# A change to a kernel

A Trainium2 kernel in Tile for eight cores. Each change is traced through the code before it is run; then its result is given, and at the end why.

## The inputs

From the reference program:

~~~python
kernel_name = 'mk_adaln_d2_jaxref_r4_4881b5'
~~~

The reference program's inputs, by name, type and shape, before any split over the cores:

~~~text
L0_attn_query: bfloat16 [4, 1024, 256]
L0_attn_Wq: bfloat16 [256, 256]
L0_attn_bq: bfloat16 [256]
L0_attn_Wk: bfloat16 [256, 256]
L0_attn_bk: bfloat16 [256]
L0_attn_Wv: bfloat16 [256, 256]
L0_attn_bv: bfloat16 [256]
L0_attn_Wo: bfloat16 [256, 256]
L0_attn_bo: bfloat16 [256]
L0_attn_conv_w: bfloat16 [16, 16, 3]
L0_attn_conv_b: bfloat16 [16]
L0_ffn_W_fc: bfloat16 [1024, 256]
L0_ffn_W_proj: bfloat16 [256, 1024]
L0_c: bfloat16 [4, 256]
L0_wmod: bfloat16 [256, 1536]
L1_attn_Wq: bfloat16 [256, 256]
L1_attn_bq: bfloat16 [256]
L1_attn_Wk: bfloat16 [256, 256]
L1_attn_bk: bfloat16 [256]
L1_attn_Wv: bfloat16 [256, 256]
L1_attn_bv: bfloat16 [256]
L1_attn_Wu: bfloat16 [256, 256]
L1_attn_bu: bfloat16 [256]
L1_attn_Wo: bfloat16 [256, 256]
L1_attn_bo: bfloat16 [256]
L1_attn_scale: bfloat16 [256]
L1_ffn_Wg: bfloat16 [256, 8]
L1_ffn_W1: bfloat16 [8, 256, 512]
L1_ffn_W2: bfloat16 [8, 256, 512]
L1_ffn_W3: bfloat16 [8, 512, 256]
L1_c: bfloat16 [4, 256]
L1_wmod: bfloat16 [256, 1536]
~~~

## The kernel

This version passes the check below. Parts that the changes do not touch are left out, as marked.

~~~python
import numpy as np
from concourse import mybir
import concourse.bass as bass
from concourse.masks import make_identity
F32 = mybir.dt.float32
F16 = mybir.dt.float16
BF = mybir.dt.bfloat16
FR = mybir.dt.float32r
A = mybir.ActivationFunctionType
O = mybir.AluOpType
AX = mybir.AxisListType.X
THETA = None
def _spike_count(y):
    mem, s = 0.0, 0
    for _ in range(5):
        r = 1.0 if mem > 1.0 else 0.0
        mem = 0.9 * mem + y - r
        s += mem > 1.0
    return s
def _thresholds():
    th = []
    for j in range(1, 6):
        lo, hi = 0.0, 4.0
        for _ in range(80):
            mid = 0.5 * (lo + hi)
            if _spike_count(mid) >= j:
                hi = mid
            else:
                lo = mid
        th.append(lo)
    return th
def input_shard_spec():
    b = ("core_a", "core_b")
    return {
        "L0_attn_query": (b, None, None),
        "L0_c": (b, None),
        "L1_c": (b, None),
        "L0_attn_conv_w": ("hbm", None, None),
    }
def kernel(tc, ins, outs):
    nc = tc.nc
    out = outs[0]
    pe, act, dve, pool, sp = nc.tensor, nc.scalar, nc.vector, nc.gpsimd, nc.sync
    pid = nc.partition_id()
    hf = pid % 2
# ... lines 46 to 49 left out
    with (
        tc.sbuf_pool(name="const", bufs=1) as cp,
        tc.sbuf_pool(name="main", bufs=1) as mp,
        tc.sbuf_pool(name="work", bufs=2) as wp,
    ):
        _body(tc, nc, ins, outs[0], pid, hf, flag_dram, cp, mp, wp)
def _body(tc, nc, ins, out, pid, hf, flag_dram, cp, mp, wp):
    pe, act, dve, pool, sp = nc.tensor, nc.scalar, nc.vector, nc.gpsimd, nc.sync
    x_in = ins["L0_attn_query"]
    orecv = cp.tile([128, 8, 512], BF, name="orecv")
    srecv = cp.tile([128, 8, 256], BF, name="srecv")
    yrecv = [cp.tile([128, 8, 512], BF, name="yrecv%d" % i) for i in range(2)]
    kcm = tc.sbuf_pool(name="attk", bufs=1)
    kp = kcm.__enter__()
    scm = tc.sbuf_pool(name="stage0", bufs=1)
    s0 = scm.__enter__()
    xt = mp.tile([128, 8, 256], BF, name="xt")
    sp.dma_start(out=xt[:, 0:4, :], in_=x_in[0, bass.ds(hf * 512, 512), :].rearrange("(j p) e -> p j e", p=128))
    sp.dma_start(out=xt[:, 4:8, :], in_=x_in[0, bass.ds(512 - hf * 512, 512), :].rearrange("(j p) e -> p j e", p=128))
    def load(name, shape, src, eng=sp, dtype=BF, pool_=cp):
        t = pool_.tile(shape, dtype, name=name)
        eng.dma_start(out=t[:], in_=src)
        return t
    def stash(dst, src, eng=sp):
        eng.dma_start(out=dst, in_=src)
        return dst
    def part(t, lo_, a):
        return lambda f: t[:].rearrange("p r f -> p (r f)")[:, lo_ : lo_ + a * f].rearrange("p (a f) -> p a f", a=a)
    c0 = load("c0", [128, 2], ins["L0_c"][0].rearrange("(a p) -> p a", p=128), act)
    wm0a = stash(part(orecv, 0, 2)(512), ins["L0_wmod"][:, 0:512].rearrange("(a p) f -> p a f", p=128), act)
    wk = load("wk", [128, 2, 256], ins["L0_attn_Wk"][:, :].rearrange("(a p) f -> p a f", p=128), act, pool_=s0)
    wq = load("wq", [128, 2, 256], ins["L0_attn_Wq"][:, :].rearrange("(a p) f -> p a f", p=128), act, pool_=s0)
    cw = load("cw", [16, 8, 3], ins["L0_attn_conv_w"][:, :, :].rearrange("o h t -> h o t"))
    flg = cp.tile([128, 4], F32, name="flg")
    sp.dma_start(out=flg[:], in_=flag_dram[bass.ds(pid, 1), :].broadcast_to([128, 4]))
    bk0 = load("bk0", [128, 2], ins["L0_attn_bk"][:].rearrange("(a p) -> p a", p=128))
    bq0 = load("bq0", [128, 2], ins["L0_attn_bq"][:].rearrange("(a p) -> p a", p=128))
    wv = s0.tile([128, 2, 256], BF, name="wv")
    bv0 = cp.tile([128, 2], BF, name="bv0")
    for i in range(2):
        rows = bass.ds(hf * 128 if i == 0 else 128 - hf * 128, 128)
        sp.dma_start(out=wv[:, i, :], in_=ins["L0_attn_Wv"][rows, :])
        sp.dma_start(out=bv0[:, i : i + 1], in_=ins["L0_attn_bv"][rows].rearrange("(p a) -> p a", a=1))
    wm0b = stash(part(orecv, 1024, 2)(1024), ins["L0_wmod"][:, 512:1536].rearrange("(a p) f -> p a f", p=128))
    bo0 = load("bo0", [1, 256], ins["L0_attn_bo"][:].rearrange("(a p) -> a p", a=1))
    wo = cp.tile([128, 2, 256], BF, name="wo")
    wo_src = ins["L0_attn_Wo"]
    sp.dma_start(out=wo[:, :, 0:128], in_=wo_src[:, bass.ds(hf * 128, 128)].rearrange("(a p) f -> p a f", p=128))
    sp.dma_start(out=wo[:, :, 128:256], in_=wo_src[:, bass.ds(128 - hf * 128, 128)].rearrange("(a p) f -> p a f", p=128))
    wfc = stash(part(yrecv[0], 0, 8)(256), ins["L0_ffn_W_fc"][:, :].rearrange("(a p) f -> p a f", p=128))
    wpj = stash(part(yrecv[0], 2048, 2)(1024), ins["L0_ffn_W_proj"][:, :].rearrange("(a p) f -> p a f", p=128))
    c1 = load("c1", [128, 2], ins["L1_c"][0].rearrange("(a p) -> p a", p=128))
    bq1 = load("bq1", [128, 2], ins["L1_attn_bq"][:].rearrange("(a p) -> p a", p=128))
    bk1 = load("bk1", [128, 2], ins["L1_attn_bk"][:].rearrange("(a p) -> p a", p=128))
    sc1 = load("sc1", [128, 2], ins["L1_attn_scale"][:].rearrange("(a p) -> p a", p=128))
    bvu1 = cp.tile([1, 512], BF, name="bvu1")
    sp.dma_start(out=bvu1[:, 0:256], in_=ins["L1_attn_bv"][:].rearrange("(a p) -> a p", a=1))
    sp.dma_start(out=bvu1[:, 256:512], in_=ins["L1_attn_bu"][:].rearrange("(a p) -> a p", a=1))
    bo1 = load("bo1", [1, 256], ins["L1_attn_bo"][:].rearrange("(a p) -> a p", a=1))
    wg = load("wg", [128, 2, 8], ins["L1_ffn_Wg"][:, :].rearrange("(a p) f -> p a f", p=128))
    mw1 = cp.tile([128, 8, 2, 512], BF, name="mw1")
    mw2 = cp.tile([128, 8, 2, 512], BF, name="mw2")
    for h in range(2):
        e = slice(4 * h, 4 * h + 4)
        sp.dma_start(out=mw1[:, e], in_=ins["L1_ffn_W1"][e].rearrange("x (a p) f -> p x a f", p=128))
        sp.dma_start(out=mw2[:, e], in_=ins["L1_ffn_W2"][e].rearrange("x (a p) f -> p x a f", p=128))
    QT = kp.tile([128, 2, 1024], FR, name="QT")
    Kp = kp.tile([128, 2, 2, 514], F32, name="Kp")
    V = kp.tile([128, 8, 8, 17], F16, name="V")
    xT = s0.tile([128, 2, 1024], BF, name="xT")
    rbc = s0.tile([128, 1024], F32, name="rbc")
    wt = cp.tile([128, 2, 24], F32, name="wt")
    wfcT = cp.tile([128, 2, 1024], BF, name="wfcT")
    wpjT = cp.tile([128, 8, 256], BF, name="wpjT")
    woTg = cp.tile([128, 2, 256], F16, name="woTg")
    l1T = {n: cp.tile([128, 2, 256], BF, name="l1T" + n) for n in ("Wq", "Wk")}
    l1vuT = cp.tile([128, 2, 512], BF, name="l1vuT")
    l1oT = cp.tile([128, 2, 256], F16, name="l1oT")
    sched = tc.manual_schedule()
    sched.__enter__()
    id32 = cp.tile([128, 128], F32, name="id32")
    id16 = cp.tile([128, 128], F16, name="id16")
    idb = cp.tile([128, 128], BF, name="idb")
    make_identity(nc, id32[:])
    dve.tensor_copy(idb[:], id32[:])
    dve.tensor_copy(id16[:], id32[:])
    phalf = cp.tile([128, 8], F32, name="phalf")
    pool.memset(phalf[:], -0.5)
    sel = cp.tile([16, 256], BF, name="sel")
    pool.memset(sel[:], 1.0)
    pool.affine_select(out=sel[:], in_=sel[:], pattern=[[1, 256]], compare_op=O.is_ge, fill=0.0, base=0, channel_multiplier=-16)
    pool.affine_select(out=sel[:], in_=sel[:], pattern=[[-1, 256]], compare_op=O.is_ge, fill=0.0, base=15, channel_multiplier=16)
    ones_row = cp.tile([1, 128], F16, name="ones_row")
    pool.memset(ones_row[:], 1.0)
    pool.memset(V[:], 1.0)
    cmask = cp.tile([128, 128], F32, name="cmask")
    pool.memset(cmask[:], 1.0)
    pool.affine_select(out=cmask[:], in_=cmask[:], pattern=[[1, 128]], compare_op=O.is_ge, fill=0.0, base=0, channel_multiplier=-1)
    bmask = cp.tile([128, 4, 32], F32, name="bmask")
    pool.memset(bmask[:], 1.0)
    pool.affine_select(out=bmask[:], in_=bmask[:], pattern=[[-32, 4], [0, 32]], compare_op=O.is_ge, fill=0.0, base=0, channel_multiplier=1)
    pool.affine_select(out=bmask[:], in_=bmask[:], pattern=[[32, 4], [0, 32]], compare_op=O.is_ge, fill=0.0, base=31, channel_multiplier=-1)
    def rstd_of(var_ap, n, tag):
        v = wp.tile([128, 8], F32, name="rv_" + tag, tag="rv")
        r = wp.tile([128, 8], F32, name="rr_" + tag, tag="rr", bufs=4)
        pool.tensor_scalar(v[:, :n], var_ap, 1e-5, 1.0, op0=O.add, op1=O.mult)
        pool.tensor_tensor(r[:, :n], v[:, :n], phalf[:, :n], op=O.pow)
        return r
    def stats(src, mv):
        st = wp.tile([128, 6], F32, name="bst", tag="bst", bufs=4)
        dve.bn_stats(st[:], src)
        dve.bn_aggr(mv, st[:])
    def vcopy(d, s):
        dve.tensor_copy(d, s)
    def acopy(d, s):
        act.activation(d, s, A.Copy)
    def silu_col(c, tag):
        t = cp.tile([128, 2], F32, name="sct" + tag)
        cf = cp.tile([128, 2], F32, name="scf" + tag)
        s = cp.tile([128, 2], F32, name="scs" + tag)
        s2 = cp.tile([128, 2, 2], F16, name="scp" + tag)
        act.activation(t[:], c[:], A.Tanh, scale=0.5)
        dve.tensor_scalar(cf[:], c[:], 0.5, None, op0=O.mult)
        dve.scalar_tensor_tensor(s[:], t[:], 1.0, cf[:], op0=O.add, op1=O.mult)
        dve.tensor_copy(s2[:, 0, :], s[:])
        dve.tensor_tensor(s2[:, 1, :], s[:], s2[:, 0, :], op=O.subtract)
        return s2
    def columns(ps, s2, wsl, vs, tag):
        n = 2 * len(vs)
        for i, v in enumerate(vs):
            for hh in range(2):
                for k in range(2):
                    pe.matmul(ps[:, 2 * i + hh : 2 * i + hh + 1], lhsT=wsl(v)[:, k, hh * 128 : hh * 128 + 128],
                              rhs=s2[:, 0, k : k + 1], start=k == 0, stop=k == 1)
        cols = cp.tile([128, n], F32, name="cols" + tag)
        dve.tensor_copy(cols[:], ps[:, 0:n])
        for i in range(1, len(vs), 2):
            dve.tensor_scalar(cols[:, 2 * i : 2 * i + 2], ps[:, 2 * i : 2 * i + 2], 1.0, None, op0=O.add)
        return cols
    def gates(ps, s2, wsl, tag, scratch):
        for g_, v in enumerate((2, 5)):
# ... lines 191 to 195 left out
        g = cp.tile([128, 512], F32, name="gate" + tag)
        ab = scratch.tile([128, 512], F32, name="gab" + tag, tag="gab", bufs=1)
        act.activation(ab[:], ps[:], A.Abs, scale=2.0)
        dve.tensor_scalar(g[:], ps[:], 0.0, 0.5, op0=O.is_ge, op1=O.subtract)
        dve.scalar_tensor_tensor(g[:], ab[:], 0.5, g[:], op0=O.max, op1=O.mult)
        return g
    pcm = tc.psum_pool(name="ps0", bufs=2)
    pp = pcm.__enter__()
    def transpose_x(n):
        ps = pp.tile([128, 2, 4, 128], BF, name="trx", tag="trw")
        for k in range(2):
            for jj in range(4):
                pe.transpose(ps[:, k, jj, :], xt[:, 4 * n + jj, k * 128 : k * 128 + 128], idb[:])
        acopy(xT[:, :, n * 512 : n * 512 + 512], ps[:].rearrange("p k j f -> p k (j f)"))
    mv = cp.tile([128, 8, 2], F32, name="mv0")
    r = cp.tile([128, 8], F32, name="r0")
    r2 = cp.tile([128, 2, 8], F16, name="r2")
    def x_stats(n):
        js = slice(4 * n, 4 * n + 4)
        for j in range(4 * n, 4 * n + 4):
            stats(xt[:, j, :], mv[:, j, :])
        pool.tensor_scalar(r[:, js], mv[:, js, 1], 1e-5, 1.0, op0=O.add, op1=O.mult)
        pool.tensor_tensor(r[:, js], r[:, js], phalf[:, js], op=O.pow)
    def r_split(n):
        js = slice(4 * n, 4 * n + 4)
        dve.tensor_copy(r2[:, 0, js], r[:, js])
        dve.tensor_tensor(r2[:, 1, js], r[:, js], r2[:, 0, js], op=O.subtract)
    def r_row(n):
        pr = pp.tile([128, 512], F32, name="pr", tag="prj")
        for j in range(4):
            for z_ in range(2):
                jj = 4 * n + j
                pe.matmul(pr[:, j * 128 : j * 128 + 128], lhsT=r2[:, z_, jj : jj + 1].to_broadcast([128, 128]), rhs=id16[:], start=z_ == 0, stop=z_ == 1)
        acopy(rbc[:, n * 512 : n * 512 + 512], pr[:])
    rs = cp.tile([128, 2, 3, 2], F32, name="rs")
    nmean = cp.tile([128, 3, 2], F32, name="nmean")
    prow = pp.tile([128, 512], F32, name="prow", tag="prow", bufs=1)
    def shift(i, w, a):
        junk = s0.tile([128, 256], BF, name="wjunk", tag="wjunk", bufs=2)
        dve.scalar_tensor_tensor(junk[:], prow[:, 0:256], 1.0, w[:, a, :], op0=O.mult, op1=O.mult, accum_out=rs[:, 1, i, a : a + 1])
    def scaled(i, w, a):
        wf = s0.tile([128, 256], F32, name="wf", tag="wf", bufs=4)
        dve.scalar_tensor_tensor(wf[:], prow[:, 256:512], 1.0, w[:, a, :], op0=O.add, op1=O.mult, accum_out=rs[:, 0, i, a : a + 1])
        dve.tensor_scalar(nmean[:, i, a : a + 1], rs[:, 0, i, a : a + 1], -1.0 / 256.0, None, op0=O.mult)
        return wf
    def part_hi(i, a, wf):
        h = s0.tile([128, 256], F16, name="wh", tag="wh", bufs=4)
        act.activation(h[:], wf[:], A.Identity, bias=nmean[:, i, a : a + 1])
        return h
    def part_lo(i, a, wf, h):
        l = s0.tile([128, 256], F16, name="wl", tag="wl", bufs=4)
        dve.scalar_tensor_tensor(l[:], wf[:], nmean[:, i, a : a + 1], h[:], op0=O.add, op1=O.subtract)
        return l
    def weight_parts(i, w):
        wf = [scaled(i, w, a) for a in range(2)]
        h = [part_hi(i, a, wf[a]) for a in range(2)]
        l = [part_lo(i, a, wf[a], h[a]) for a in range(2)]
        return h, l
    def weight_T(i, parts):
        ts = []
        for z_ in range(2):
            t = s0.tile([128, 2, 256], F16, name="wT%d%d" % (i, z_))
            ps = pp.tile([128, 2, 2, 128], F16, name="trq", tag="trw")
            for a in range(2):
                for k in range(2):
                    pe.transpose(ps[:, k, a, :], parts[z_][a][:, k * 128 : k * 128 + 128], id16[:])
            (vcopy if z_ else acopy)(t[:].rearrange("p k (a f) -> p (k a) f", a=2), ps[:].rearrange("p k a f -> p (k a) f"))
            ts.append(t)
        return ts
    def project(w, m, n):
        ps = pp.tile([128, 512], F32, name="prj", tag="prj")
        i = 0
        for z_ in range(2):
            for k in range(2):
                pe.matmul(ps[:], lhsT=w[z_][:, k, m * 128 : m * 128 + 128], rhs=xT[:, k, n * 512 : n * 512 + 512], start=i == 0, stop=i == 3)
                i += 1
        return ps
    def k_out(m, n):
        ps = project(wkT, m, n)
        dve.tensor_tensor(Kp[:, m, n, 1:513], ps[:], rbc[:, n * 512 : n * 512 + 512], op=O.mult)
    def k_pads(m):
        for n, col, src, f, c in ((0, 0, (1, 512), 0, 0), (1, 513, (0, 1), 0, 0), (0, 513, (1, 1), 1, 1), (1, 0, (0, 512), 1, 1)):
            act.activation(Kp[:, m, n, col : col + 1], Kp[:, m, src[0], src[1] : src[1] + 1], A.Identity, scale=flg[:, f : f + 1], bias=padc[:, c, m : m + 1])
    def q_scale(m, n):
        ps = project(wqT, m, n)
        qf = s0.tile([128, 512], F32, name="qf", tag="qf", bufs=2)
        dve.tensor_tensor(qf[:], ps[:], rbc[:, n * 512 : n * 512 + 512], op=O.mult)
        act.activation(QT[:, m, n * 512 : n * 512 + 512], qf[:], A.Identity, scale=0.25, bias=bq[:, m : m + 1])
    Kc = {}
    def conv_steps(o, m, eng):
        if m == 0:
            Kc[o] = kp.tile([128, 2, 1024], FR, name="kc", tag="kc", bufs=4)
        taps = [Kp[:, m, :, t : t + 512] for t in range(3)]
        w = [wt[:, m, 3 * o + t : 3 * o + t + 1] for t in range(3)]
        dst = Kc[o][:, m, :].rearrange("p (s f) -> p s f", s=2)
        if eng is dve:
            a = kp.tile([128, 2, 512], F32, name="cva", tag="cva", bufs=2)
            first = (lambda: act.activation(a[:], taps[1], A.Copy, scale=w[1])) if o == 0 else (lambda: dve.tensor_scalar(a[:], taps[1], w[1], None, op0=O.mult))
            return [
                first,
                lambda: dve.scalar_tensor_tensor(a[:], taps[0], w[0], a[:], op0=O.mult, op1=O.add),
                lambda: dve.scalar_tensor_tensor(dst, taps[2], w[2], a[:], op0=O.mult, op1=O.add),
            ]
        a = kp.tile([128, 2, 512], F32, name="cpa", tag="cpa", bufs=1)
        b = kp.tile([128, 2, 512], F32, name="cpb", tag="cpb", bufs=1)
        return [
            lambda: pool.tensor_scalar(a[:], taps[0], w[0], 0.0, op0=O.mult, op1=O.add),
            lambda: pool.tensor_scalar(b[:], taps[1], w[1], 0.0, op0=O.mult, op1=O.add),
            lambda: pool.tensor_tensor(a[:], a[:], b[:], op=O.add),
            lambda: pool.tensor_scalar(b[:], taps[2], w[2], 0.0, op0=O.mult, op1=O.add),
            lambda: pool.tensor_tensor(dst, a[:], b[:], op=O.add),
        ]
    def conv(o, m, eng):
        for f in conv_steps(o, m, eng):
            f()
    s_0 = silu_col(c0, "0")
    x_stats(0)
    transpose_x(0)
    for k in range(2):
        pe.matmul(prow[:], lhsT=s_0[:, 0, k : k + 1].to_broadcast([128, 128]), rhs=wm0a[:, k, :], start=k == 0, stop=k == 1)
    transpose_x(1)
    kparts = weight_parts(1, wk)
    x_stats(1)
    wkT = weight_T(1, kparts)
    for a in range(2):
        shift(1, wk, a)
    bk = cp.tile([128, 2], F32, name="bk")
    dve.tensor_tensor(bk[:], rs[:, 1, 1, :], bk0[:], op=O.add)
    padc = cp.tile([128, 2, 2], F32, name="padc")
    dve.tensor_scalar(padc[:, 0, :], bk[:], flg[:, 2:3], None, op0=O.mult)
    dve.tensor_scalar(padc[:, 1, :], bk[:], flg[:, 0:1], -1.0, op0=O.mult, op1=O.mult)
    pw = pp.tile([128, 2, 24], F32, name="pw", tag="small", bufs=1)
    for m in range(2):
        pe.matmul(pw[:, m, :], lhsT=sel[:, m * 128 : m * 128 + 128], rhs=cw[:].rearrange("h o t -> h (o t)"), start=True, stop=True)
    r_split(0)
    r_row(0)
    r_split(1)
    r_row(1)
    dve.tensor_copy(wt[:], pw[:])
    k_out(0, 0)
    k_out(0, 1)
    k_pads(0)
    qparts = weight_parts(0, wq)
    c00 = conv_steps(0, 0, dve)
    c01 = conv_steps(0, 1, dve)
    c00[0]()
    k_out(1, 0)
    k_out(1, 1)
    k_pads(1)
    c00[1]()
    c01[0]()
    c00[2]()
    wqT = weight_T(0, qparts)
    for a in range(2):
        shift(0, wq, a)
    bq = cp.tile([128, 2], F32, name="bq")
    dve.tensor_tensor(bq[:], rs[:, 1, 0, :], bq0[:], op=O.add)
    dve.tensor_scalar(bq[:], bq[:], 0.25, None, op0=O.mult)
    q_scale(0, 1)
    q_scale(1, 1)
    c01[1]()
    c01[2]()
    wvT = s0.tile([128, 2, 128], F16, name="wvT")
    wf = scaled(2, wv, 0)
    vh = part_hi(2, 0, wf)
    psv = pp.tile([128, 2, 128], F16, name="trv", tag="trw")
    for k in range(2):
        pe.transpose(psv[:, k, :], vh[:, k * 128 : k * 128 + 128], id16[:])
    acopy(wvT[:], psv[:])
    for j2 in range(4):
        ps = pp.tile([128, 2, 128], F32, name="prv", tag="prj")
        for jj in range(2):
            j = 2 * j2 + jj
            for k in range(2):
                pe.matmul(ps[:, jj, :], lhsT=xT[:, k, j * 128 : j * 128 + 128], rhs=wvT[:, k, :], start=k == 0, stop=k == 1)
            act.activation(V[:, j, :, 0:16], ps[:, jj, :].rearrange("p (o d) -> p o d", o=8), A.Copy, scale=r[:, j : j + 1])
    q_scale(0, 0)
    q_scale(1, 0)
    for a in range(2):
        shift(2, wv, a)
    cv = cp.tile([128, 2], F32, name="cv")
    dve.tensor_tensor(cv[:], rs[:, 1, 2, :], bv0[:], op=O.add)
    pcm.__exit__(None, None, None)
    scm.__exit__(None, None, None)
    Oo = mp.tile([128, 4, 8, 16], F16, name="Oo")
    Own = mp.tile([128, 4, 8, 16], F16, name="Own")
    ORDER = [4, 5, 6, 7, 0, 1, 2, 3]
    units = [(o, q) for o in range(8) for q in ORDER]
    w0 = lambda v: wm0b[:, :, v * 256 - 512 : v * 256 - 256]
    late = {}
    with (
        tc.psum_pool(name="psS", bufs=3, reuse_waits="tile") as pS,
        tc.psum_pool(name="psT", bufs=1, reuse_waits="tile") as pT,
        tc.psum_pool(name="psO", bufs=1, reuse_waits="tile") as pO,
        tc.sbuf_pool(name="att", bufs=3, reuse_waits="tile") as ap,
    ):
        P, PT, OP = {}, {}, {}
        Obank = pO.tile([128, 2, 8, 17], F32, name="Obank")
        def scores(i):
            o, q = units[i]
            S = pS.tile([128, 1024], F32, name="S", tag="S")
            for m in range(2):
                for n in range(2):
                    pe.matmul(S[:, n * 512 : n * 512 + 512], lhsT=QT[:, m, q * 128 : q * 128 + 128], rhs=Kc[o][:, m, n * 512 : n * 512 + 512], start=m == 0, stop=m == 1)
            nm = ap.tile([128, 1], F32, name="nm", tag="nm", bufs=4)
            dve.tensor_reduce(nm[:], S[:], axis=AX, op=O.max, negate=True)
            return S, nm
        def expo(i, S, nm):
            P[i] = ap.tile([128, 1024], F16, name="P", tag="P", bufs=4)
            act.activation(P[i][:], S[:], A.Exp, bias=nm[:])
        def transp(i):
            ps = pT.tile([128, 1024], F16, name="pt", tag="pt")
            for kb in range(8):
                pe.transpose(ps[:, kb * 128 : kb * 128 + 128], P[i][:, kb * 128 : kb * 128 + 128], id16[:])
            PT[i] = ap.tile([128, 1024], F16, name="PT", tag="PT")
            if i % 2:
                dve.tensor_copy(PT[i][:], ps[:])
            else:
                act.activation(PT[i][:], ps[:], A.Copy)
            del P[i]
        def av(i):
            o, q = units[i]
            for kb in range(8):
                pe.matmul(Obank[:, o % 2, q, :], lhsT=PT[i][:, kb * 128 : kb * 128 + 128], rhs=V[:, kb, o, :], start=kb == 0, stop=kb == 7)
            del PT[i]
        def norm_o(i):
            o, q = units[i]
            if q in (7, 3):
                g = 4 if q == 7 else 0
                rc = ap.tile([128, 4], F32, name="rc", tag="rc")
                dve.reciprocal(rc[:], Obank[:, o % 2, g : g + 4, 16])
                dst = Oo if q == 7 else Own
                dve.tensor_tensor(dst[:, :, o, :], Obank[:, o % 2, g : g + 4, 0:16], rc[:].unsqueeze(2).to_broadcast([128, 4, 16]), op=O.mult)
        def side_w(dsts, blocks, copy):
            ps = pT.tile([128, 8, 128], BF, name="ptw", tag="pt")
            for i, b in enumerate(blocks):
                pe.transpose(ps[:, i, :], b, idb[:])
            copy(dsts, ps)
        def side_gate():
            late["gate0"] = gates(pT.tile([128, 512], F32, name="ptg", tag="pt"), s_0, w0, "0", ap)
        def side_cols():
            late["cols0"] = columns(pT.tile([128, 8], F32, name="ptc", tag="pt"), s_0, w0, (3, 4), "0")
        def side_wo():
            def out_(d, ps):
                for k in range(2):
                    dve.tensor_tensor(woTg[:, k, :], ps[:, 2 * k : 2 * k + 2, :].rearrange("p a f -> p (a f)"), late["gate0"][:, 0:256], op=O.mult)
            side_w(None, [wo[:, a, k * 128 : k * 128 + 128] for k in range(2) for a in range(2)], out_)
            late["gbo"] = cp.tile([1, 256], F16, name="gbo")
            dve.tensor_tensor(late["gbo"][:], bo0[:], late["gate0"][0:1, 0:256], op=O.mult)
        def side_fc(k, copy):
            side_w(wfcT[:, k, :].rearrange("p (a f) -> p a f", a=8), [wfc[:, a, k * 128 : k * 128 + 128] for a in range(8)], lambda d, ps: copy(d, ps[:]))
        def side_pj(a, copy):
            side_w(wpjT[:, :, a * 128 : a * 128 + 128], [wpj[:, a, f * 128 : f * 128 + 128] for f in range(8)], lambda d, ps: copy(d, ps[:]))
        side = {6: side_gate, 9: side_cols, 12: side_wo, 15: lambda: side_fc(0, acopy), 18: lambda: side_fc(1, vcopy), 21: lambda: side_pj(0, acopy), 24: lambda: side_pj(1, vcopy)}
        for o in (1, 2, 3):
            for m in range(2):
                conv(o, m, pool)
        n = len(units)
        for i in range(n + 3):
# ... lines 455 to 458 left out
            if i in (13, 20, 28):
                for m in range(2):
                    conv({13: 5, 20: 6, 28: 7}[i], m, pool)
            if i == 34:
                cc_cm = tc.collective(replica_groups=[list(range(8))], shared_outs=[orecv[:], srecv[:], yrecv[0][:], yrecv[1][:]], sems=4)
                cc = cc_cm.__enter__()
            sc = scores(i) if i < n else None
            if 0 <= i - 3 < n:
                av(i - 3)
                norm_o(i - 3)
            if 0 <= i - 2 < n:
                transp(i - 2)
            if sc:
                expo(i, *sc)
            if i in side:
                side[i]()
            if i - 3 == n - 5:
                cc.remote_dma_broadcast_einops(orecv[:], Oo[:].rearrange("p j o d -> p (j o d)").bitcast(BF), remote_sem=cc.sems[0], repeat="R p f -> S p R f")
                cc.wait_inc(cc.sems[0], 16, acquire=[orecv[:]])
    sched.__exit__(None, None, None)
    cols0, gate0, gbo = late["cols0"], late["gate0"], late["gbo"]
    kcm.__exit__(None, None, None)
    lcm = tc.sbuf_pool(name="late", bufs=1, reuse_waits="tile")
    mp = lcm.__enter__()
    l1w = {n: mp.tile([128, 2, 256], BF, name="l1" + n) for n in ("Wk", "Wq", "Wv", "Wu", "Wo")}
    wm1 = mp.tile([128, 2, 1536], BF, name="wm1")
    sp.dma_start(out=wm1[:], in_=ins["L1_wmod"][:, :].rearrange("(a p) f -> p a f", p=128))
    for n, t in l1w.items():
        sp.dma_start(out=t[:], in_=ins["L1_attn_" + n][:, :].rearrange("(a p) f -> p a f", p=128))
    mw3 = mp.tile([128, 8, 4, 256], BF, name="mw3")
    for h in range(2):
        e = slice(4 * h, 4 * h + 4)
        sp.dma_start(out=mw3[:, e], in_=ins["L1_ffn_W3"][e].rearrange("x (a p) f -> p x a f", p=128))
    fcm = tc.sbuf_pool(name="ffn", bufs=2, reuse_waits="tile")
    wp = fcm.__enter__()
    x1 = mp.tile([128, 4, 256], F32, name="x1")
    x2 = mp.tile([128, 4, 256], F32, name="x2")
    x3 = mp.tile([128, 4, 256], F32, name="x3")
    theta = _thresholds()
    def norm_T(pp, x, cols, ci, dst, tag):
        for j in range(4):
            m_ = wp.tile([128, 2], F32, name="mv" + tag, tag="mvn", bufs=4)
            stats(x[:, j, :], m_[:])
            r = rstd_of(m_[:, 1:2], 1, tag + str(j))
            xn_ = wp.tile([128, 256], F16, name="xn" + tag, tag="xnn", bufs=4)
            dve.tensor_scalar(xn_[:], x[:, j, :], m_[:, 0:1], r[:, 0:1], op0=O.subtract, op1=O.mult)
            pt = pp.tile([128, 2, 128], F16, name="ptn" + tag, tag="ptn")
            for k in range(2):
                pe.transpose(pt[:, k, :], xn_[:, k * 128 : k * 128 + 128], id16[:])
            for k in range(2):
                act.activation(dst[:, k, j * 128 : j * 128 + 128], pt[:, k, :], A.Identity, scale=cols[:, ci + 2 + k : ci + 3 + k], bias=cols[:, ci + k : ci + k + 1])
    with tc.psum_pool(name="ps2", bufs=2) as pp:
        orot = mp.tile([128, 512], F16, name="orot")
        peer = orecv[:].rearrange("p (b h) f -> p b h f", h=2)
        dve.tensor_copy(orot[:].bitcast(BF), peer[:, bass.ds(pid // 2, 1), bass.ds(1 - hf, 1), :].rearrange("p a b f -> p (a b f)"))
        OT = mp.tile([128, 2, 512], F16, name="OT")
        for j in range(4):
            pt = pp.tile([128, 2, 128], F16, name="pto", tag="ptn")
            pe.transpose(pt[:, 0, :], Own[:, j].rearrange("p o d -> p (o d)"), id16[:])
            pe.transpose(pt[:, 1, :], orot[:, j * 128 : j * 128 + 128], id16[:])
            for k in range(2):
                act.activation(OT[:, k, j * 128 : j * 128 + 128], pt[:, k, :], A.Identity, bias=cv[:, k : k + 1])
            px = pp.tile([128, 256], F32, name="px", tag="px")
            for k in range(2):
                pe.matmul(px[:], lhsT=OT[:, k, j * 128 : j * 128 + 128], rhs=woTg[:, k, :], start=k == 0, stop=False)
            pe.matmul(px[:], lhsT=ones_row[:], rhs=gbo[:], start=False, stop=True)
            dve.tensor_tensor(x1[:, j, :], px[:], xt[:, j, :], op=O.add)
        h2 = mp.tile([128, 2, 512], F16, name="h2")
        norm_T(pp, x1, cols0, 0, h2, "a")
        hid = wp.tile([128, 8, 512], BF, name="hid", bufs=1)
        for f in range(8):
            ph = pp.tile([128, 512], F32, name="ph", tag="ph")
            for k in range(2):
                pe.matmul(ph[:], lhsT=wfcT[:, k, f * 128 : f * 128 + 128], rhs=h2[:, k, :], start=k == 0, stop=k == 1)
            rl = wp.tile([128, 512], F16, name="rl", tag="rl", bufs=3)
            act.activation(rl[:], ph[:], A.Relu)
            dve.tensor_tensor(hid[:, f, :], rl[:], rl[:], op=O.mult)
        gb5 = cp.tile([128, 256], F32, name="gb5")
        dve.tensor_scalar(gb5[:], gate0[:, 256:512], 0.2, None, op0=O.mult)
        for j in range(4):
            py = pp.tile([128, 256], F32, name="py", tag="px")
            for f in range(8):
                pe.matmul(py[:], lhsT=hid[:, f, j * 128 : j * 128 + 128], rhs=wpjT[:, f, :], start=f == 0, stop=f == 7)
            cnt = wp.tile([128, 256], BF, name="cnt", tag="cnt")
            dve.tensor_scalar(cnt[:], py[:], theta[0], None, op0=O.is_gt)
            for t in theta[1:]:
                dve.scalar_tensor_tensor(cnt[:], py[:], t, cnt[:], op0=O.is_gt, op1=O.add)
            sg = wp.tile([128, 256], F32, name="sg", tag="sg")
            dve.tensor_tensor(sg[:], cnt[:], gb5[:], op=O.mult)
            dve.tensor_tensor(x2[:, j, :], sg[:], x1[:, j, :], op=O.add)
        def transw(dst, blocks, copy):
            ps = pp.tile([128, 8, 128], BF, name="trw", tag="ptn")
            for i, b in enumerate(blocks):
                pe.transpose(ps[:, i, :], b, idb[:])
            if copy:
                copy(dst, ps[:, 0 : len(blocks), :])
            return ps
# ... lines 556 to 561 left out
        cols1 = columns(pp.tile([128, 8], F32, name="pc1", tag="px"), s_1, w1, (0, 1, 3, 4), "1")
        gate1 = gates(pp.tile([128, 512], F32, name="pg1", tag="ph"), s_1, w1, "1", wp)
        pso = transw(None, [l1w["Wo"][:, a, k * 128 : k * 128 + 128] for k in range(2) for a in range(2)], None)
        sc1f = cp.tile([128, 2], F32, name="sc1f")
# ... lines 566 to 568 left out
        gbo1 = cp.tile([1, 256], F16, name="gbo1")
        dve.tensor_tensor(gbo1[:], bo1[:], gate1[0:1, 0:256], op=O.mult)
        bqf = cp.tile([128, 4], F32, name="bqf")
        bqm = cp.tile([128, 4], F32, name="bqm")
# ... lines 573 to 575 left out
        h3 = mp.tile([128, 2, 512], F16, name="h3")
# ... lines 577 to 580 left out
    q1 = wp.tile([128, 2, 512], F16, name="q1", bufs=1)
    k1 = wp.tile([128, 2, 512], F16, name="k1", bufs=1)
    kn = wp.tile([128, 4, 256], F16, name="kn", bufs=1)
    vu = wp.tile([128, 4, 512], F16, name="vu", bufs=1)
    St = wp.tile([128, 4, 2, 128], BF, name="St", bufs=1)
# ... lines 586 to 589 left out
    ):
        for i, (w, dst) in enumerate(((l1T["Wk"], k1), (l1T["Wq"], q1))):
            bi = 2 if i == 0 else 0
            for m in range(2):
                ps = pp.tile([128, 512], F32, name="pqk", tag="b")
                for k in range(2):
                    pe.matmul(ps[:], lhsT=w[:, k, m * 128 : m * 128 + 128], rhs=h3[:, k, :], start=k == 0, stop=k == 1)
                e = wp.tile([128, 512], F32, name="eluE", tag="eluE")
                a = wp.tile([128, 512], F32, name="eluA", tag="eluA")
# ... lines 599 to 601 left out
        for j in range(4):
            ps = pp.tile([128, 512], F32, name="pvu", tag="b")
# ... lines 604 to 607 left out
        for j in range(4):
            pt = pp.tile([128, 2, 128], F16, name="ptk", tag="b")
# ... lines 610 to 612 left out
        Sps = [pS.tile([128, 128], F32, name="S%d" % m) for m in range(2)]
# ... lines 614 to 620 left out
        Rm = wp.tile([128, 2, 128], BF, name="Rm", bufs=1)
        first = srecv[:].rearrange("p (b h) f -> p b h f", h=2)[:, :, 0, :]
        dve.tensor_scalar(Rm[:].rearrange("p m f -> p (m f)"), first[:, bass.ds(pid // 2, 1), :].rearrange("p a f -> p (a f)"), flg[:, 0:1], None, op0=O.mult)
        z = wp.tile([128, 4, 256], F16, name="z", bufs=1)
        ET = {}
        for cpair in range(2):
            eps = [pE.tile([128, 4, 128], F32, name="e%d" % hl, tag="e%d" % hl) for hl in range(4)]
# ... lines 628 to 633 left out
            for hl in range(4):
                t = wp.tile([128, 4, 128], BF, name="et", tag="et", bufs=8)
                dve.tensor_tensor(t[:], eps[hl][:], cmask[:].unsqueeze(1).to_broadcast([128, 4, 128]), op=O.mult)
                ET[cpair, hl] = t
        for j in range(4):
            po = pp.tile([128, 256], F32, name="po", tag="b")
# ... lines 640 to 651 left out
            sq = wp.tile([128, 256], BF, name="sq", tag="sq")
            ss = wp.tile([128, 2], F32, name="ss", tag="ss", bufs=4)
            act.activation(sq[:], po[:], A.Square, accum_out=ss[:, 0:1])
            rm = wp.tile([128, 2], F32, name="rm", tag="rm", bufs=4)
            pool.tensor_scalar(ss[:, 1:2], ss[:, 0:1], 1.0 / 256.0, 0.0, op0=O.mult, op1=O.add)
            half = wp.tile([128, 1], F32, name="half", tag="half", bufs=4)
# ... lines 658 to 662 left out
        zT = wp.tile([128, 2, 512], F16, name="zT", bufs=1)
        for j in range(4):
            pt = pp.tile([128, 2, 128], F16, name="ptz", tag="b")
# ... lines 666 to 668 left out
            px = pp.tile([128, 256], F32, name="px3", tag="b")
# ... lines 670 to 676 left out
    h4 = mp.tile([128, 2, 512], F16, name="h4")
    acc = mp.tile([128, 4, 256], F32, name="acc")
# ... lines 679 to 682 left out
    ):
        norm_T(pG, x3, cols1, 4, h4, "c")
        comb = mp.tile([128, 4, 8], F32, name="comb")
        pl = pG.tile([128, 4, 8], F32, name="pl", tag="ptn")
# ... lines 687 to 689 left out
        lg = mp.tile([128, 4, 8], F32, name="lg")
        dve.tensor_copy(lg[:], pl[:])
        top = mp.tile([128, 4, 8], F32, name="top")
        for j in range(4):
            dve.max(top[:, j, :], lg[:, j, :])
        wd = mp.tile([128, 4, 2], F32, name="wd")
# ... lines 696 to 699 left out
        cm = mp.tile([128, 2, 4, 8], F32, name="cm")
# ... lines 701 to 704 left out
        for e in range(8):
            g = wp.tile([128, 4, 512], F16, name="moeg", tag="moeg")
            for f in range(4):
                pa = pH.tile([128, 512], F32, name="pa", tag="pa")
                pb = pH.tile([128, 512], F32, name="pbm", tag="pb")
# ... lines 710 to 713 left out
                s = wp.tile([128, 512], F16, name="sil", tag="sil", bufs=3)
                act.activation(s[:], pa[:], A.Silu)
                dve.tensor_tensor(g[:, f, :], pb[:], s[:], op=O.mult)
            for j in range(4):
                py = pY.tile([128, 256], F32, name="pym", tag="py")
# ... lines 719 to 724 left out
        ys = mp.tile([128, 4, 256], BF, name="ys")
        for g2 in range(2):
            for j in (2 * g2, 2 * g2 + 1):
                t = wp.tile([128, 256], F32, name="fin", tag="fin")
# ... lines 729 to 741 left out
~~~

## The check

Each version is built for the chip and then run in the instruction-level simulator with its race detector on. The run must end, and the outputs must be finite and agree with the reference within bounds. A version can fail by a data race, a semaphore race, a deadlock, NaN or inf, wrong values, a read of memory that it has not written, or a refusal by the build. The simulator fills memory that was never written with NaN and refuses most reads of bytes that still belong to an earlier tile. Tile gives a tile its slot at its first write; tiles of one tag take their slots in the order in which the code first writes them, while other ready work may be reordered; a deadlock over slots is found when the kernel is built. The race detector takes semaphore waits and drains, with what follows from them, as order. Queue order serves between TensorE's matmuls and transposes, except in the row-tile case below; on another engine it does not order a compute instruction's write after an earlier compute instruction's read, whatever the distance. It also counts as data races, when nothing orders them, two engines on one PSUM bank and 32-partition quadrant, reads included; two matmuls from different row tiles of one tiling mode into one bank and quadrant; and two Pool instructions in which different Q7 cores both read or both write the same 16 partitions, the cores being counted from each operand's start partition. A wait on an engine's compute instruction covers its earlier compute instructions. Most reads of SBUF or PSUM bytes last written under another tensor's name are refused, padding included.

## Change 1, to the kernel above

~~~diff
--- before.py
+++ after.py
@@ -78,7 +78,7 @@
     c0 = load("c0", [128, 2], ins["L0_c"][0].rearrange("(a p) -> p a", p=128), act)
     wm0a = stash(part(orecv, 0, 2)(512), ins["L0_wmod"][:, 0:512].rearrange("(a p) f -> p a f", p=128), act)
     wk = load("wk", [128, 2, 256], ins["L0_attn_Wk"][:, :].rearrange("(a p) f -> p a f", p=128), act, pool_=s0)
-    wq = load("wq", [128, 2, 256], ins["L0_attn_Wq"][:, :].rearrange("(a p) f -> p a f", p=128), act, pool_=s0)
+    wq = load("wq", [128, 2, 256], ins["L0_attn_Wq"][:, :].rearrange("(a p) f -> p a f", p=128), sp, pool_=s0)
     cw = load("cw", [16, 8, 3], ins["L0_attn_conv_w"][:, :, :].rearrange("o h t -> h o t"))
     flg = cp.tile([128, 4], F32, name="flg")
     sp.dma_start(out=flg[:], in_=flag_dram[bass.ds(pid, 1), :].broadcast_to([128, 4]))
@@ -98,10 +98,6 @@
     sp.dma_start(out=wo[:, :, 128:256], in_=wo_src[:, bass.ds(128 - hf * 128, 128)].rearrange("(a p) f -> p a f", p=128))
     wfc = stash(part(yrecv[0], 0, 8)(256), ins["L0_ffn_W_fc"][:, :].rearrange("(a p) f -> p a f", p=128))
     wpj = stash(part(yrecv[0], 2048, 2)(1024), ins["L0_ffn_W_proj"][:, :].rearrange("(a p) f -> p a f", p=128))
-    c1 = load("c1", [128, 2], ins["L1_c"][0].rearrange("(a p) -> p a", p=128))
-    bq1 = load("bq1", [128, 2], ins["L1_attn_bq"][:].rearrange("(a p) -> p a", p=128))
-    bk1 = load("bk1", [128, 2], ins["L1_attn_bk"][:].rearrange("(a p) -> p a", p=128))
-    sc1 = load("sc1", [128, 2], ins["L1_attn_scale"][:].rearrange("(a p) -> p a", p=128))
     bvu1 = cp.tile([1, 512], BF, name="bvu1")
     sp.dma_start(out=bvu1[:, 0:256], in_=ins["L1_attn_bv"][:].rearrange("(a p) -> a p", a=1))
     sp.dma_start(out=bvu1[:, 256:512], in_=ins["L1_attn_bu"][:].rearrange("(a p) -> a p", a=1))
@@ -210,10 +206,12 @@
     mv = cp.tile([128, 8, 2], F32, name="mv0")
     r = cp.tile([128, 8], F32, name="r0")
     r2 = cp.tile([128, 2, 8], F16, name="r2")
-    def x_stats(n):
+    def x_stats(n, js_of):
         js = slice(4 * n, 4 * n + 4)
-        for j in range(4 * n, 4 * n + 4):
+        for j in js_of:
             stats(xt[:, j, :], mv[:, j, :])
+        if js_of[-1] % 4 != 3:
+            return
         pool.tensor_scalar(r[:, js], mv[:, js, 1], 1e-5, 1.0, op0=O.add, op1=O.mult)
         pool.tensor_tensor(r[:, js], r[:, js], phalf[:, js], op=O.pow)
     def r_split(n):
@@ -246,11 +244,6 @@
         l = s0.tile([128, 256], F16, name="wl", tag="wl", bufs=4)
         dve.scalar_tensor_tensor(l[:], wf[:], nmean[:, i, a : a + 1], h[:], op0=O.add, op1=O.subtract)
         return l
-    def weight_parts(i, w):
-        wf = [scaled(i, w, a) for a in range(2)]
-        h = [part_hi(i, a, wf[a]) for a in range(2)]
-        l = [part_lo(i, a, wf[a], h[a]) for a in range(2)]
-        return h, l
     def weight_T(i, parts):
         ts = []
         for z_ in range(2):
@@ -262,8 +255,8 @@
             (vcopy if z_ else acopy)(t[:].rearrange("p k (a f) -> p (k a) f", a=2), ps[:].rearrange("p k a f -> p (k a) f"))
             ts.append(t)
         return ts
-    def project(w, m, n):
-        ps = pp.tile([128, 512], F32, name="prj", tag="prj")
+    def project(w, m, n, ps=None):
+        ps = pp.tile([128, 512], F32, name="prj", tag="prj") if ps is None else ps
         i = 0
         for z_ in range(2):
             for k in range(2):
@@ -275,9 +268,9 @@
         dve.tensor_tensor(Kp[:, m, n, 1:513], ps[:], rbc[:, n * 512 : n * 512 + 512], op=O.mult)
     def k_pads(m):
         for n, col, src, f, c in ((0, 0, (1, 512), 0, 0), (1, 513, (0, 1), 0, 0), (0, 513, (1, 1), 1, 1), (1, 0, (0, 512), 1, 1)):
-            act.activation(Kp[:, m, n, col : col + 1], Kp[:, m, src[0], src[1] : src[1] + 1], A.Identity, scale=flg[:, f : f + 1], bias=padc[:, c, m : m + 1])
-    def q_scale(m, n):
-        ps = project(wqT, m, n)
+            pool.tensor_scalar(Kp[:, m, n, col : col + 1], Kp[:, m, src[0], src[1] : src[1] + 1], flg[:, f : f + 1], padc[:, c, m : m + 1], op0=O.mult, op1=O.add)
+    def q_scale(m, n, ps=None):
+        ps = project(wqT, m, n, ps)
         qf = s0.tile([128, 512], F32, name="qf", tag="qf", bufs=2)
         dve.tensor_tensor(qf[:], ps[:], rbc[:, n * 512 : n * 512 + 512], op=O.mult)
         act.activation(QT[:, m, n * 512 : n * 512 + 512], qf[:], A.Identity, scale=0.25, bias=bq[:, m : m + 1])
@@ -309,14 +302,27 @@
         for f in conv_steps(o, m, eng):
             f()
     s_0 = silu_col(c0, "0")
-    x_stats(0)
-    transpose_x(0)
     for k in range(2):
         pe.matmul(prow[:], lhsT=s_0[:, 0, k : k + 1].to_broadcast([128, 128]), rhs=wm0a[:, k, :], start=k == 0, stop=k == 1)
+    x_stats(0, range(4))
+    transpose_x(0)
+    wfk = [scaled(1, wk, a) for a in range(2)]
     transpose_x(1)
-    kparts = weight_parts(1, wk)
-    x_stats(1)
-    wkT = weight_T(1, kparts)
+    x_stats(1, range(4, 6))
+    khi = [part_hi(1, a, wfk[a]) for a in range(2)]
+    klo = [part_lo(1, a, wfk[a], khi[a]) for a in range(2)]
+    x_stats(1, range(6, 8))
+    wkT = weight_T(1, (khi, klo))
+    r_split(0)
+    r_row(0)
+    pw = pp.tile([128, 2, 24], F32, name="pw", tag="small", bufs=1)
+    for m in range(2):
+        pe.matmul(pw[:, m, :], lhsT=sel[:, m * 128 : m * 128 + 128], rhs=cw[:].rearrange("h o t -> h (o t)"), start=True, stop=True)
+    dve.tensor_copy(wt[:], pw[:])
+    r_split(1)
+    wfq = [scaled(0, wq, a) for a in range(2)]
+    k_out(0, 0)
+    r_row(1)
     for a in range(2):
         shift(1, wk, a)
     bk = cp.tile([128, 2], F32, name="bk")
@@ -324,59 +330,49 @@
     padc = cp.tile([128, 2, 2], F32, name="padc")
     dve.tensor_scalar(padc[:, 0, :], bk[:], flg[:, 2:3], None, op0=O.mult)
     dve.tensor_scalar(padc[:, 1, :], bk[:], flg[:, 0:1], -1.0, op0=O.mult, op1=O.mult)
-    pw = pp.tile([128, 2, 24], F32, name="pw", tag="small", bufs=1)
-    for m in range(2):
-        pe.matmul(pw[:, m, :], lhsT=sel[:, m * 128 : m * 128 + 128], rhs=cw[:].rearrange("h o t -> h (o t)"), start=True, stop=True)
-    r_split(0)
-    r_row(0)
-    r_split(1)
-    r_row(1)
-    dve.tensor_copy(wt[:], pw[:])
-    k_out(0, 0)
     k_out(0, 1)
+    qhi = [part_hi(0, a, wfq[a]) for a in range(2)]
     k_pads(0)
-    qparts = weight_parts(0, wq)
+    qlo = [part_lo(0, a, wfq[a], qhi[a]) for a in range(2)]
     c00 = conv_steps(0, 0, dve)
     c01 = conv_steps(0, 1, dve)
     c00[0]()
+    wfv = scaled(2, wv, 0)
     k_out(1, 0)
+    c00[1]()
     k_out(1, 1)
     k_pads(1)
-    c00[1]()
+    wqT = weight_T(0, (qhi, qlo))
+    c00[2]()
     c01[0]()
-    c00[2]()
-    wqT = weight_T(0, qparts)
     for a in range(2):
         shift(0, wq, a)
     bq = cp.tile([128, 2], F32, name="bq")
     dve.tensor_tensor(bq[:], rs[:, 1, 0, :], bq0[:], op=O.add)
     dve.tensor_scalar(bq[:], bq[:], 0.25, None, op0=O.mult)
     q_scale(0, 1)
+    c01[1]()
     q_scale(1, 1)
-    c01[1]()
     c01[2]()
-    wvT = s0.tile([128, 2, 128], F16, name="wvT")
-    wf = scaled(2, wv, 0)
-    vh = part_hi(2, 0, wf)
-    psv = pp.tile([128, 2, 128], F16, name="trv", tag="trw")
-    for k in range(2):
-        pe.transpose(psv[:, k, :], vh[:, k * 128 : k * 128 + 128], id16[:])
-    acopy(wvT[:], psv[:])
-    for j2 in range(4):
-        ps = pp.tile([128, 2, 128], F32, name="prv", tag="prj")
-        for jj in range(2):
-            j = 2 * j2 + jj
-            for k in range(2):
-                pe.matmul(ps[:, jj, :], lhsT=xT[:, k, j * 128 : j * 128 + 128], rhs=wvT[:, k, :], start=k == 0, stop=k == 1)
-            act.activation(V[:, j, :, 0:16], ps[:, jj, :].rearrange("p (o d) -> p o d", o=8), A.Copy, scale=r[:, j : j + 1])
-    q_scale(0, 0)
-    q_scale(1, 0)
     for a in range(2):
         shift(2, wv, a)
     cv = cp.tile([128, 2], F32, name="cv")
     dve.tensor_tensor(cv[:], rs[:, 1, 2, :], bv0[:], op=O.add)
     pcm.__exit__(None, None, None)
-    scm.__exit__(None, None, None)
+    wvT = s0.tile([128, 2, 128], F16, name="wvT")
+    def v_weights(ps):
+        vh = part_hi(2, 0, wfv)
+        for k in range(2):
+            pe.transpose(ps[:, k, :], vh[:, k * 128 : k * 128 + 128], id16[:])
+        acopy(wvT[:], ps[:])
+    def v_out(n, ps):
+        for jj in range(4):
+            j = 4 * n + jj
+            for k in range(2):
+                pe.matmul(ps[:, jj, :], lhsT=xT[:, k, j * 128 : j * 128 + 128], rhs=wvT[:, k, :], start=k == 0, stop=k == 1)
+        for jj in range(4):
+            j = 4 * n + jj
+            act.activation(V[:, j, :, 0:16], ps[:, jj, :].rearrange("p (o d) -> p o d", o=8), A.Copy, scale=r[:, j : j + 1])
     Oo = mp.tile([128, 4, 8, 16], F16, name="Oo")
     Own = mp.tile([128, 4, 8, 16], F16, name="Own")
     ORDER = [4, 5, 6, 7, 0, 1, 2, 3]
@@ -446,6 +442,14 @@
             side_w(wfcT[:, k, :].rearrange("p (a f) -> p a f", a=8), [wfc[:, a, k * 128 : k * 128 + 128] for a in range(8)], lambda d, ps: copy(d, ps[:]))
         def side_pj(a, copy):
             side_w(wpjT[:, :, a * 128 : a * 128 + 128], [wpj[:, a, f * 128 : f * 128 + 128] for f in range(8)], lambda d, ps: copy(d, ps[:]))
+        def psum_t(shape, dt=F32):
+            return pT.tile(shape, dt, name="pts", tag="pt")
+        before = {
+            1: lambda: v_out(0, psum_t([128, 4, 128])),
+            2: lambda: v_out(1, psum_t([128, 4, 128])),
+            3: lambda: (q_scale(0, 0, psum_t([128, 512])), q_scale(1, 0, psum_t([128, 512]))),
+        }
+        v_weights(psum_t([128, 2, 128], F16))
         side = {6: side_gate, 9: side_cols, 12: side_wo, 15: lambda: side_fc(0, acopy), 18: lambda: side_fc(1, vcopy), 21: lambda: side_pj(0, acopy), 24: lambda: side_pj(1, vcopy)}
         for o in (1, 2, 3):
             for m in range(2):
@@ -462,6 +466,8 @@
             if i == 34:
                 cc_cm = tc.collective(replica_groups=[list(range(8))], shared_outs=[orecv[:], srecv[:], yrecv[0][:], yrecv[1][:]], sems=4)
                 cc = cc_cm.__enter__()
+            if i in before:
+                before[i]()
             sc = scores(i) if i < n else None
             if 0 <= i - 3 < n:
                 av(i - 3)
@@ -477,10 +483,15 @@
                 cc.wait_inc(cc.sems[0], 16, acquire=[orecv[:]])
     sched.__exit__(None, None, None)
     cols0, gate0, gbo = late["cols0"], late["gate0"], late["gbo"]
+    scm.__exit__(None, None, None)
     kcm.__exit__(None, None, None)
     lcm = tc.sbuf_pool(name="late", bufs=1, reuse_waits="tile")
     mp = lcm.__enter__()
     l1w = {n: mp.tile([128, 2, 256], BF, name="l1" + n) for n in ("Wk", "Wq", "Wv", "Wu", "Wo")}
+    c1 = load("c1", [128, 2], ins["L1_c"][0].rearrange("(a p) -> p a", p=128), pool_=mp)
+    bq1 = load("bq1", [128, 2], ins["L1_attn_bq"][:].rearrange("(a p) -> p a", p=128), pool_=mp)
+    bk1 = load("bk1", [128, 2], ins["L1_attn_bk"][:].rearrange("(a p) -> p a", p=128), pool_=mp)
+    sc1 = load("sc1", [128, 2], ins["L1_attn_scale"][:].rearrange("(a p) -> p a", p=128), pool_=mp)
     wm1 = mp.tile([128, 2, 1536], BF, name="wm1")
     sp.dma_start(out=wm1[:], in_=ins["L1_wmod"][:, :].rearrange("(a p) f -> p a f", p=128))
     for n, t in l1w.items():
~~~

### Trace

1. Hunks in diff order.
 - `wq` loads on `sp` instead of `act`. Same tile in `s0`.
 - The `c1`, `bq1`, `bk1`, `sc1` loads leave `cp`. They return at the end in pool "late".
 - `x_stats(n, js_of)` can be called in pieces, with the Pool part only on the last piece. It touches `mv` and `r`.
 - `weight_parts` is removed and inlined. Tags `wf`, `wh`, `wl`.
 - `project` and `q_scale` take an optional PSUM tile.
 - `k_pads` moves from ScalarE to Pool. It touches `Kp`, `flg`, `padc`.
 - The stage-0 order changes: `prow`, `r_row`, `pw`, `wfq`, `wfv`, shifts, convs.
 - `v_weights`, `v_out` and the n=0 `q_scale` calls move into the attention section, on `pT` tag "pt" (one buffer).
 - `scm.__exit__` moves to after attention, so `s0` coexists with "att".

2. `x_stats` by hand.
 - `range(4)` with n=0: the last j is 3, 3 % 4 = 3, so Pool runs on `js` 0:4.
 - `range(4, 6)` with n=1: 5 % 4 = 1, so it returns.
 - `range(6, 8)`: 7 % 4 = 3, so Pool runs on columns 4:8. `mv` 4, 5 come from the earlier call and 6, 7 from this one.
 - `r_split(0)` follows the first call, and `r_split(1)` follows the last. No column is read unwritten.

3. Stage-0 producers.
 - `scaled(1, wk, a)` reads `prow[:, 256:512]`. The two `prow` matmuls now stand above it, with `s_0` and `wm0a` ready.
 - `k_out(0, 0)` needs `rbc` 0:512 (`r_row(0)`, above) and `wkT` (above).
 - `k_out(0, 1)` needs `r_row(1)`, which is above it.
 - `k_pads(0)` needs `padc`, and `padc` needs `bk`, which comes from `shift(1, wk, a)`. All three precede it.
 - `c00[0]()` needs `wt`, copied from `pw` much earlier.
 - `wqT = weight_T(0, (qhi, qlo))` precedes both `q_scale(_, 1)` calls, and `bq` is computed before them too.

4. Slots in stage 0.
 - `wf` has four: wfk0, wfk1, wfq0, wfq1. `wfv` is the fifth and takes wfk0's slot, whose last reader is `klo[0]`, earlier in the code.
 - `wh` has four: khi, khi, qhi, qhi. `vh` is the fifth and takes khi[0]'s slot, whose readers are `part_lo` and the `weight_T(1, ...)` transposes, both earlier.
 - `prj` has two: pr(0), k(0,0), pr(1), k(0,1) and so on. Each is drained by ScalarE or VectorE before the second next writer.
 - `trw` order is trx, trx, trq, trq, trq, trq, each copied out at once.
 - Does the code order close a cycle across engines? PE runs prow, trx, wkT, r_row(0), pw, k(0,0), r_row(1). DVE runs the `wfk`, `klo` and `vcopy` work, then r_split(0), wt, r_split(1), wfq, k(0,0). Every wait points to an earlier line, so no cycle forms.

5. `k_pads` on Pool: `pool.tensor_scalar(..., flg[:, f : f + 1], padc[:, c, m : m + 1], op0=O.mult, op1=O.add)`.
 - All operands are fp32 in SBUF, and the two pointer scalars share a dtype. The Trainium skill's PSUM page bars GpSimd from PSUM, and no operand lies there.
 - The value is in·flg + padc, the same as Identity(scale·in + bias).
 - Are any partitions shared between Q7 cores? Every operand starts at partition 0, so core k stays on partitions 16k to 16k+15.
 - Columns 0 and 513 are written and 1 and 512 are read, so the four instructions do not overlap.
 - `c00[0]` reads `taps[1]`, columns 1:513 only. Taps 0 and 2 read the pads in later instructions, which Tile orders by semaphore.

6. PSUM in attention. `psS` takes 3 × 4096 bytes = 6 banks, `pT` 1 and `pO` 1 (2·8·17·4 = 1088 bytes), so 8 in all.
 - `psum_t([128, 4, 128])` is 2048 bytes and `psum_t([128, 512])` is 2048 bytes. Each is one bank.
 - In `v_out` four groups share a bank, and each `start` clears the bank's bits. Does that damage a partial sum? Each group finishes (k = 0, 1) before the next starts, and clearing leaves data alone, so the finished columns stand.
 - ScalarE reads only after all eight matmuls in code, and Tile orders same-bank pairs of engines.
 - `psum_t([128, 2, 128], F16)` matches the fp16 transposes and is written in full before `acopy`.

7. The loop by hand, with bufs=1 on "pt".
 - Before it: `v_weights`, copied out by ScalarE.
 - i=0: scores(0), q=4.
 - i=1: v_out(0), then scores(1), q=5.
 - i=2: v_out(1), scores(2), then transp(0), copied by ScalarE.
 - i=3: the tuple runs `q_scale(0, 0, ...)` to its end, including its DVE read, then makes the second tile. scores(3), av(0), transp(1) follow.
 - i=4: scores(4), q=0, reads `QT` 0:128, written at i=3.
 - av(0) at i=3 reads all eight `V[:, kb, 0, :]`, written at i=1 (j 0 to 3) and i=2 (j 4 to 7). Column 16 keeps the memset 1.0.
 - A middle trip, i=20, is not in `before` and is unchanged there. The last, i=66, runs only av(63).
 - The wait for "pt" at i=3 is for ScalarE's copy of transp(0), which precedes expo(2) and depends on nothing later. No deadlock.

8. Lifetimes. `xT`, `wvT`, `wqT`, `rbc`, `wfv` and `qf` sit in `s0`, open until after the loop. Exit order is the att block, `scm`, `kcm`: the reverse of entry.

9. SBUF during attention, in bytes per partition, 32-byte padded, from printed tiles.
 - `cp`: receive buffers 28672; loaded weights and biases 36096; wt, transposed weights and l1 tiles 14528; constants 2848; silu, cols and gates 4416; statistics 352; late small ones 2144. Sum 89056.
 - "main" 6144 and "work" 128: running 95328.
 - `kp`: QT 8192, Kp 8224, V 2176, kc 32768, cva 8192, cpa and cpb 8192 = 67744: running 163072.
 - `s0`: xT and rbc 8192, wk, wq, wv 3072, wjunk 1024, wf 4096, wh and wl 4096, wT 4096, qf 4096, wvT 512 = 29184: running 192256.
 - "att": P 8192, PT 6144, nm 128, rc 96, gab 2048 = 16608: total 208864.
 - The Trainium skill's SBUF page gives about 208 KiB usable, 212992 bytes. About 4128 remain. It fits on the printed lines, though left-out tiles could eat into this; the four moved loads free 128 bytes.

10. The moved loads go to "late" through `load(..., pool_=mp)`, after `mp` is rebound. Their readers lie in omitted lines of the later stage; the pool opens before them, and its `reuse_waits="tile"` holds the DMA until old readers of those bytes finish. `wq` on the `sp` queue has a completion semaphore from Tile, so the reader still waits.

11. Weighing. The riskiest new access is the late write of `V` and `QT` from inside the loop; it closes at `1:`, `2:`, `3:` of `before`, ahead of av(0) at i=3 and scores(4). The largest remaining doubt is the SBUF total, about 4 KiB under the limit with some tiles unseen. No fault was found in order, values or slots, so the forecast is a pass.

Verdict before the run: it passes the check (chance of passing: 77 in 100).

### Result

The version passed the check.

## Why change 1 passed

A near version deadlocked:

~~~text
concourse.bass_interp.DeadlockException: Deadlock detected!
Core 0, ins I-430, BassTilePoolBoundary (release boundary of pool ps0) from kernel.py::356 deadlocked waiting for instruction I-671, InstTensorScalarPtr from kernel.py::233 to complete in instruction I-430
Core 0, ins I-430, BassTilePoolBoundary (release boundary of pool ps0) from kernel.py::356 deadlocked waiting for instruction I-673, InstTensorScalarPtr from kernel.py::233 to complete in instruction I-430
Core 0, ins I-430, BassTilePoolBoundary (release boundary of pool ps0) from kernel.py::356 deadlocked waiting for instruction I-3914, BassTileRelease from test.py::544 to start in instruction I-430
[cut]
~~~

From that version to this one:

~~~diff
--- before.py
+++ after.py
@@ -338,4 +338,5 @@
     c01 = conv_steps(0, 1, dve)
     c00[0]()
+    wfv = scaled(2, wv, 0)
     k_out(1, 0)
     c00[1]()
@@ -354,16 +355,15 @@
     q_scale(1, 1)
     c01[2]()
+    for a in range(2):
+        shift(2, wv, a)
+    cv = cp.tile([128, 2], F32, name="cv")
+    dve.tensor_tensor(cv[:], rs[:, 1, 2, :], bv0[:], op=O.add)
     pcm.__exit__(None, None, None)
     wvT = s0.tile([128, 2, 128], F16, name="wvT")
-    cv = cp.tile([128, 2], F32, name="cv")
     def v_weights(ps):
-        vh = part_hi(2, 0, scaled(2, wv, 0))
+        vh = part_hi(2, 0, wfv)
         for k in range(2):
             pe.transpose(ps[:, k, :], vh[:, k * 128 : k * 128 + 128], id16[:])
         acopy(wvT[:], ps[:])
-    def v_shift():
-        for a in range(2):
-            shift(2, wv, a)
-        dve.tensor_tensor(cv[:], rs[:, 1, 2, :], bv0[:], op=O.add)
     def v_out(n, ps):
         for jj in range(4):
@@ -451,5 +451,5 @@
         }
         v_weights(psum_t([128, 2, 128], F16))
-        side = {5: v_shift, 6: side_gate, 9: side_cols, 12: side_wo, 15: lambda: side_fc(0, acopy), 18: lambda: side_fc(1, vcopy), 21: lambda: side_pj(0, acopy), 24: lambda: side_pj(1, vcopy)}
+        side = {6: side_gate, 9: side_cols, 12: side_wo, 15: lambda: side_fc(0, acopy), 18: lambda: side_fc(1, vcopy), 21: lambda: side_pj(0, acopy), 24: lambda: side_pj(1, vcopy)}
         for o in (1, 2, 3):
             for m in range(2):
~~~

The easiest place to break was the reading of `prow`, a tile of pool ps0. `scaled` reads `prow[:, 256:512]` and `shift` reads `prow[:, 0:256]`; `pcm.__exit__(None, None, None)` then gives the pool's banks back, and the attention pools follow.

Here `wfv = scaled(2, wv, 0)` stands in stage 0, both `shift(2, wv, a)` calls stand above the exit, and `v_weights` reads `wfv`, an SBUF tile of `s0`, which stays open, and no longer `prow`. So no access to `prow` is left behind the boundary.

The near version kept `scaled(2, wv, 0)` inside `v_weights` and the shifts in `v_shift` at `side` entry 5, all issued after the exit. Its message says that the release boundary I-430 of ps0 waits for two InstTensorScalarPtr instructions, I-671 and I-673, both from one source line, and for a BassTileRelease. Nothing above line 338 differs between the two versions, and counted from the hunk headers line 233 is the `dve.scalar_tensor_tensor` of `shift`. The pair is therefore the two calls in `v_shift` for a = 0 and 1, since both numbers come after I-430. No printed line of the message names the read in `scaled`. By the message, the pool's boundary waits for accesses to its tiles that come later in the manual order. Here they stand behind the VectorE reductions of `scores(0)` to `scores(5)`. The S tiles of those scores take 6 of the 8 banks, and ps0 held 6 (two each for "trw" and "prj", one each for `prow` and "small"), so the two share banks, and that work likely needs the bank of `prow`, which its late readers still hold.

The moved PSUM work that remains uses `pT` tiles, so the boundary does not wait for it.

On a chip. No chip run of this version is shown, and a pass in the simulator leaves that open.

The trace in hindsight. The forecast was right, but no step tested the deciding point: that every `prow` reader stands before `pcm.__exit__`. Step 8 treats the tiles of `s0` and the exits of the att block, `scm` and `kcm`, not that of `pcm`, and step 3 covers who writes `prow`, not when its pool closes. Step 11 therefore names the `V` and `QT` writes as riskiest, which does not close this risk.

Step 7 is false in "the last, i=66, runs only av(63)": `norm_o(63)` follows it, since q=3 there. Recounted and right: 8 banks in step 6; in step 9, 67744 for `kp`, 29184 for `s0`, 16608 for "att".

The pass settles the SBUF doubt, which rested partly on left-out tiles. Step 10's readers of the moved loads are in left-out lines; the run settles them for the simulator.

To carry over. When work is moved past the exit of a PSUM pool under a manual schedule, list every reader and writer of that pool's tiles, including those inside helper functions called later, and check that none is issued behind work that needs the same banks for a later pool.
